# A change to a kernel

A Trainium2 kernel in raw Bass. Each change is traced through the code before it is run; then its result is given, and at the end why.

## The inputs

From the reference program:

~~~python
kernel_name = 'mk_macaron_d1_jaxref_r8_6ac093'
~~~

The reference program's inputs, by name, type and shape:

~~~text
L0_attn_x: float32 [1, 2048, 256]
L0_attn_ln1_w: float32 [256]
L0_attn_ln1_b: float32 [256]
L0_attn_ln2_w: float32 [256]
L0_attn_ln2_b: float32 [256]
L0_attn_time_decay: float32 [256]
L0_attn_time_first: float32 [256]
L0_attn_tmk: float32 [256]
L0_attn_tmv: float32 [256]
L0_attn_tmr: float32 [256]
L0_attn_Wk: float32 [256, 256]
L0_attn_Wv: float32 [256, 256]
L0_attn_Wr: float32 [256, 256]
L0_attn_Wo: float32 [256, 256]
L0_attn_cmk: float32 [256]
L0_attn_cmr: float32 [256]
L0_attn_Wck: float32 [1024, 256]
L0_attn_Wcv: float32 [256, 1024]
L0_attn_Wcr: float32 [256, 256]
L0_ffn_lut: float32 [16]
L0_ffn_gate_idx: int32 [688, 256]
L0_ffn_up_idx: int32 [688, 256]
L0_ffn_down_idx: int32 [256, 688]
~~~

## The kernel

This version passes the check below. Parts that the changes do not touch are left out, as marked.

~~~python
from contextlib import ExitStack
import concourse.bass as bass
from concourse import mybir
P = 128
F32 = mybir.dt.float32
F32R = mybir.dt.float32r
I32 = mybir.dt.int32
ALU = mybir.AluOpType
ACT = mybir.ActivationFunctionType
T, C, I, H = 2048, 256, 688, 1024
EPS = 1e-5
NEG_INF = -1e38
CT = 256
NC = T // CT
TT = CT // P
KC = C // P
W = TT * C
IP = 3
# ... lines 19 to 23 left out
KH = H // P
HP = KH // 2
HID = KH + 2
LUT = 16
PARAMS = ["ln1_w", "ln1_b", "ln2_w", "ln2_b", "time_decay", "time_first", "tmk", "tmv", "tmr", "cmk", "cmr"]
SQUARE = ["Wk", "Wv", "Wr", "Wo", "Wcr"]
LOOP0, LOOP1 = 4, NC
def need(eng, sem, value):
    if isinstance(value, int) and value <= 0:
        return
    eng.wait_ge(sem, value)
def upto(per, index, count):
    if isinstance(count, int) and count <= 0:
        return 0
    return per * (count - 1) + index + 1
def build(nc, x, params, lut, idx_gate, idx_up, idx_down, square, wck, wcv, out):
    with ExitStack() as ctx:
        def sb(name, shape, dt=F32):
            return ctx.enter_context(nc.sbuf_tensor(name, [P, *shape], dt))
        def sem(name):
            return ctx.enter_context(nc.semaphore(name))
        gu = [[ctx.enter_context(nc.psum_tensor(f"gu{i}{j}", [P, 2, CT], F32)) for j in range(2)] for i in range(2)]
        bankA = ctx.enter_context(nc.psum_tensor("bankA", [P, 2, CT], F32))
        bankB = ctx.enter_context(nc.psum_tensor("bankB", [P, 2, CT], F32))
        bankC = ctx.enter_context(nc.psum_tensor("bankC", [P, 2, CT], F32))
        bankT = ctx.enter_context(nc.psum_tensor("bankT", [P, 2, CT], F32))
# ... lines 50 to 56 stand in the diff
        par = sb("par", [len(PARAMS), KC])
        lutb = sb("lutb", [LUT])
        lutd = sb("lutd", [LUT // 2])
        wdec = sb("wdec", [KC])
        upw = sb("upw", [KC])
        nupw = sb("nupw", [KC])
        mhalf, eps, minus = sb("mhalf", [TT]), sb("eps", [TT]), sb("minus", [TT])
        x_in = sb("x_in", [TT, C])
        z03_tok = sb("z03_tok", [TT, C])
        z12_tok = sb("z12_tok", [TT, C])
        z0 = [sb(f"z0{s}", [KC, CT], F32R) for s in ("_hi", "_lo")]
        sil = sb("sil", [2, W])
# ... lines 69 to 80 stand in the diff
        veps = sb("veps", [4, TT])
        rstd = sb("rstd", [4, TT])
        nbias = sb("nbias", [4, TT])
        warm = sb("warm", [TT])
        nmean = sb("nmean", [4, TT])
        veps2, scale2, shift2 = (sb(n, [2, TT]) for n in ("veps2", "scale2", "shift2"))
        DECODE = 2 * KC * I + KI * C + 2 * 8 * W
        region = sb("region", [DECODE])
        mask1 = sb("mask1", [TT, C])
        at = [0]
        def take(*shape):
            n = 1
            for s in shape:
                n *= s
            v = region[:, at[0]:at[0] + n]
            at[0] += n
            if len(shape) == 2:
                v = v.rearrange("p (a b) -> p a b", a=shape[0])
            if len(shape) == 3:
                v = v.rearrange("p (a b c) -> p a b c", a=shape[0], b=shape[1])
            return v
# ... lines 102 to 108 stand in the diff
        at[0] = 0
# ... lines 110 to 116 stand in the diff
        er = take(KC, CT)
        kv_m = take(KC, CT)
        n1 = take(KC, CT)
        n2 = take(KC, CT)
        y = take(TT, C)
        x1k = take(TT, C)
        x2 = take(TT, C)
        x12 = take(TT, C)
        th = take(TT, C)
# ... lines 126 to 140 stand in the diff
        g_ve, g_pw, g_rs = [[sem(f"g_{n}{k}") for k in range(4)] for n in ("ve", "pw", "rs")]
        g_mr = [sem(f"g_mr{k}") for k in range(4)]
        g_y, g_x12, g_x1k = sem("g_y"), sem("g_x12"), sem("g_x1k")
        a_z = [sem(f"a_z{k}") for k in range(4)]
        a_zh = {k: sem(f"a_zh{k}") for k in (0, 3)}
        v_zl = {k: sem(f"v_zl{k}") for k in (0, 3)}
        p_t = [sem(f"p_t{k}") for k in range(4)]
        p_gu, a_sil, v_h, a_hh, g_hl = ([sem(f"{n}{s}") for s in "AC"] for n in ("p_gu", "a_sil", "v_h", "a_hh", "g_hl"))
# ... lines 149 to 160 stand in the diff
        p_cr, a_th = sem("p_cr"), sem("a_th")
        p_ck, a_rl, v_h2, a_h2h, g_h2l = (sem(n) for n in ("p_ck", "a_rl", "v_h2", "a_h2h", "g_h2l"))
        p_cv, v_t3, v_x3 = sem("p_cv"), sem("v_t3"), sem("v_x3")
        def pcol(name, k):
            return par[:, PARAMS.index(name), k:k + 1]
        def flat(t):
            return t[:].rearrange("p a b -> p (a b)") if len(t.shape) == 3 else t
        def ck_bank(p):
            return gu[BANKS[TILES.index(("M", p))]][p % 2]
        TILES = [("M", 0), ("M", 1), ("M", 2), ("M", 3), ("A", 0), ("A", 1), ("A", 2), ("C", 0), ("C", 1), ("C", 2)]
        BANKS = [0, 0, 1, 1, 0, 1, 0, 1, 0, 1]
        SLOTS = [i % 2 for i in range(len(TILES))]
# ... lines 173 to 192 left out
        def wait_slot(eng, slot_of, tile, it, done):
# ... lines 194 to 198 left out
        for p in range(IP):
            c0, c1 = p * 2 * P, min((p + 1) * 2 * P, I)
            whole = [(w_gate[i][:, :, c0:c1], 0, c1 - c0) for i in range(2)]
            slices.append((idx_gu[:, 0, :, c0:c1], [whole], c1 - c0, (l_idx[p][0], 16)))
# ... lines 203 to 205 left out
                parts.append([(w_gate[i][:, :, IFULL + UPROW:], full - c0, c1 - c0) for i in range(2)])
            slices.append((idx_gu[:, 1, :, c0:c1], parts, c1 - c0, (l_idx[p][1], 16)))
        for p in range(IP):
# ... lines 209 to 219 stand in the diff
        block = ctx.enter_context(nc.Block())
        @block.sync
        def _(sp):
            sp.dma_start(lutb[:], lut).then_inc(l_lut, 16)
            def load_x(a):
                need(sp, v_x1, a)
                sp.dma_start(x_in[:], x[bass.ds(a * CT, CT), :].rearrange("(t p) c -> p t c", p=P)).then_inc(s_x, 16)
            for p in range(IP):
                c0, c1 = p * 2 * P, min((p + 1) * 2 * P, I)
                for m, idx in enumerate((idx_gate, idx_up)):
                    sp.dma_start(idx_gu[:, m, :, c0:c1], idx[:, :, c0:c1]).then_inc(l_idx[p][m], 16)
                if p == 0:
                    load_x(0)
                    sp.dma_start(par[:], params).then_inc(l_par, 16)
# ... lines 234 to 241 stand in the diff
                sp.dma_start(raw_cv[k], wcv[:, 2 * k:2 * k + 2]).then_inc(l_raw, 16)
            def store(d):
                sp.wait_ge(v_out, d + 1)
                sp.dma_start(out[bass.ds(d * CT, CT), :].rearrange("(t p) c -> p t c", p=P), out_sb).then_inc(s_out, 16)
# ... lines 246 to 248 left out
            with sp.Fori(LOOP0, LOOP1) as it:
# ... lines 250 to 253 left out
            sp.wait_ge(s_out, 16 * NC)
        @block.tensor
        def _(pe):
            def product(parts, lo_waits, terms):
                for half in range(2):
                    if half == 1:
                        for s, v in lo_waits:
                            pe.wait_ge(s, v)
                    for n, (o, weight, acts, stationary) in enumerate(terms):
                        for w, x in (((0, 0), (1, 0)) if half == 0 else ((0, 1),)):
                            l, m = (weight[w], acts[x]) if stationary == "weight" else (acts[x], weight[w])
                            first = half == 0 and n == 0 and w == 0 and parts[0]
                            last = half == 1 and n == len(terms) - 1 and parts[1]
                            mm = pe.matmul(o, l, m, start=first, stop=last, skip_group_check=True)
                return mm
            def feat(bank, weight, cols, acts):
                return [(bank[:, i, :], [u[:, k, c0:c0 + P] for u in weight], [h[:, k, :] for h in acts], "weight")
                        for i, c0 in enumerate(cols) for k in range(KC)]
            def tok(bank, weight, acts, tiles, rows=P):
# ... lines 273 to 278 stand in the diff
                for t in range(TT):
                    for f in range(KC):
                        mm = pe.transpose(bankT[:, f, t * P:(t + 1) * P], src[:, t, f * P:(f + 1) * P], ident[:])
                mm.then_inc(p_t[k], 1)
            def time_mix(b, j):
                bank, done, free_sem, count = (
# ... lines 285 to 294 stand in the diff
                    pe.wait_ge(a_h2h, upto(HP, g, c + 1))
                    mm = product((g == 0, g == HP - 1), [(g_h2l, upto(HP, g, c + 1))],
                                 tok(bankA, w_cv, hid, [(k, hid_at("M", k)) for k in (2 * g, 2 * g + 1)]))
                mm.then_inc(p_cv, 1)
            def gate_up(tile, c, it):
                s, p = "AC".index(tile[0]), tile[1]
                bank, z = gu[BANKS[TILES.index(tile)]], (z0, z3)[s]
# ... lines 302 to 304 left out
                if p < IP - 1:
                    product((True, True), lo_waits, feat(bank[0], w_gate, cols, z))
                    mm = product((True, True), [], feat(bank[1], w_up, cols, z))
                else:
                    product((True, False), lo_waits, feat(bank[0], w_gate, cols[:1], z))
# ... lines 310 to 312 left out
                    mm = product((True, True), [], feat(bank[1], w_up, cols[:1], z))
                mm.then_inc(p_gu[s], 1)
            def down(s, c, bank, pairs):
                for p in pairs:
                    pe.wait_ge(a_hh[s], upto(IP, p, c + 1))
                    at = [(k, hid_at("AC"[s], k)) for k in (2 * p, 2 * p + 1)]
                    terms = tok(bank, w_down, hid, at) if p < IP - 1 else (
                        tok(bank, w_down, hid, at[:1]) + tok(bank, w_down, hid, at[1:], ILAST))
                    mm = product((p == 0, p == IP - 1), [lo_of("AC"[s], p, c + 1)], terms)
# ... lines 322 to 344 stand in the diff
                              skip_group_check=True)
            def iteration(it, A, B, C_, D):
                a, b, c, d = it, it - 1, it - 2, it - 3
# ... lines 348 to 352 left out
                if B:
                    transposes(1, b, z12_tok, a_xn2, c + 1)
                    if not C_:
                        keep_warm(14, gu[1][1])
# ... lines 357 to 363 stand in the diff
                    transposes(0, a, z03_tok, a_xn1, b + 1)
                if C_:
                    ck(c, 2, it)
# ... lines 367 to 374 stand in the diff
                        pe.wait_ge(a_whi, 2)
                        pe.wait_ge(g_wlo, 2)
                    pe.wait_ge(a_zh[0], a + 1)
# ... lines 378 to 393 left out
                if A:
                    if B:
                        pe.wait_ge(v_n2, b + 1)
                    else:
                        pe.wait_ge(a_whi, NSL - 2)
                        pe.wait_ge(g_wlo, NSL - 2)
# ... lines 400 to 448 left out
        def _(act):
            def split_hi(dst, src):
                return act.copy(dst, src)
            def split_raws(n0, n1):
                act.wait_ge(l_raw, 16 * NRAW)
                for raw, hi, _ in raws[n0:n1]:
                    split_hi(hi, raw).then_inc(a_raw, 1)
            def decode(before, after):
                def leaves_of(n):
                    cols = slices[n][2]
                    act.wait_ge(v_bit, n + 1)
                    need(act, v_sel, 3 * (n - 1))
                    for j in reversed(range(8)):
                        if j == 0:
                            need(act, g_wlo, n - 1)
                        ins = act.activation(leaves[n % 2][:, j, 0:2 * cols], bit0[n % 2][:, 0:2 * cols], ACT.Identity,
                                             bias=lutb[:, 2 * j:2 * j + 1], scale=lutd[:, j:j + 1])
                    ins.then_inc(a_leaf, 1)
                def hi_of(n):
                    _, parts, cols, _ = slices[n]
                    act.wait_ge(v_sel, 3 * (n + 1))
                    for (hi, c0, c1), _ in parts:
                        ins = split_hi(hi, two(leaves[n % 2][:, 0], cols, c0, c1))
                    ins.then_inc(a_whi, 1)
                leaves_of(0)
                before()
# ... lines 475 to 482 stand in the diff
                    if n + 1 in BETWEEN:
                        silu(("A", BETWEEN[n + 1]), 0, 0)
                    if n + 2 < NSL:
                        leaves_of(n + 2)
            def normalise(k, c, dst, src, free):
                act.wait_ge(g_rs[k], c + 1)
                for s, v in free:
                    need(act, s, v)
                scale, shift = (rstd[:, k], nbias[:, k]) if k != 1 else (scale2[:, 1], shift2[:, 1])
                for t in range(TT):
                    ins = act.activation(dst[:, t, :], src[:, t, :], ACT.Identity, bias=shift[:, t:t + 1],
                                         scale=scale[:, t:t + 1])
                ins.then_inc(a_z[k], 1)
            def affine(k, c, xn, cy, done, wn, bn, free):
# ... lines 497 to 501 left out
                for f in range(KC):
                    ins = act.activation(xn[:, f, 1:CT + 1], bankT[:, f, :], ACT.Identity, bias=pcol(bn, f), scale=pcol(wn, f))
                ins.then_inc(done, 1)
            def iteration(it, A, B, C_, D):
                a, b, c, d = it, it - 1, it - 2, it - 3
                if C_:
                    affine(2, c, xn2, a_cy2, a_xn2, "ln2_w", "ln2_b", [(v_cm, upto(2, 1, c))])
                if D:
                    hidden_hi(("C", 2), d, [(p_dn[0], b + 1 if B else NC)])
# ... lines 511 to 518 stand in the diff
                    normalise(0, a, z03_tok, x_in, [(p_t[3], d + 1)])
                if C_:
                    act.wait_ge(p_cr, c + 1)
# ... lines 522 to 529 stand in the diff
                    hidden_hi(("M", 0), c, free)
                if A:
# ... lines 532 to 544 stand in the diff
                    hidden_hi(("M", 3), c, free)
                first = B and not C_
                if A and not first:
                    silu(("A", 0), a, it)
                if B:
                    act.activation(warm[:], mhalf[:], ACT.Exp)
                    act.wait_ge(v_ng, b + 1)
                    need(act, g_dn, b)
# ... lines 553 to 558 left out
                    for f in range(KC):
                        act.activation(ex[:, 2, f], ng[:, f], ACT.Relu, bias=upw[:, f:f + 1], scale=-1.0)
                        ins = act.activation(ex[:, 3, f], ng[:, f], ACT.Relu, bias=nupw[:, f:f + 1])
                    ins.then_inc(a_re, 1)
                    act.wait_ge(a_re, 2 * b + 2)
                    act.activation(ex[:, 2:4], ex[:, 2:4], ACT.Exp, scale=-1.0).then_inc(a_ex, 1)
                    act.wait_ge(p_r, b + 1)
# ... lines 566 to 570 left out
                free = [(p_cv, c + 1)] if C_ else [(p_dn[0], a)]
# ... lines 572 to 575 left out
                if A:
                    hidden_hi(("A", 1), a, free)
                    silu(("A", 2), a, it)
                if C_:
                    act.wait_ge(p_t[3], c + 1)
                    need(act, p_gu[1], upto(IP, IP - 1, c))
# ... lines 582 to 591 stand in the diff
                    silu(("C", 0), c, it)
                    hidden_hi(("C", 0), c, free)
                    silu(("C", 1), c, it)
                if B:
                    normalise(2, b, z12_tok, x2, [(p_t[1], b + 1)])
# ... lines 597 to 606 stand in the diff
                wait_slot(act, SLOTS, tile, it, product_of)
                gate = gu[BANKS[i]][0]
                if tile[1] < IP - 1:
# ... lines 610 to 613 left out
            def relu(c, g, it):
                act.wait_ge(p_ck, upto(HP, g, c + 1))
                wait_slot(act, SLOTS, ("M", g), it, product_of)
                act.activation(sil[:, SLOTS[TILES.index(("M", g))]], flat(ck_bank(g)), ACT.Relu).then_inc(a_rl, 1)
            def hidden_hi(tile, c, free):
                stage, p = tile
                per, ready, done = {"A": (IP, v_h[0], a_hh[0]), "C": (IP, v_h[1], a_hh[1]), "M": (HP, v_h2, a_h2h)}[stage]
                act.wait_ge(ready, upto(per, p, c + 1))
                for fs, fv in free:
# ... lines 623 to 630 stand in the diff
            def before():
                normalise(0, 0, z03_tok, x_in, [])
            def after():
                act.wait_ge(p_t[0], 1)
                split_hi(z0[0][:], bankT[:]).then_inc(a_zh[0], 1)
# ... lines 636 to 642 stand in the diff
            iteration(2, True, True, True, False)
            iteration(3, True, True, True, True)
            with act.Fori(LOOP0, LOOP1) as it:
# ... lines 646 to 650 left out
        def _(dve):
            def lo(dst, whole, hi):
                return dve.tensor_tensor(dst, whole, hi.bitcast(F32), ALU.subtract)
            def prologue():
                dve.wait_ge(l_lut, 16)
                dve.tensor_tensor(lutd[:], lutb[:, 1:LUT:2], lutb[:, 0:LUT:2], ALU.subtract).then_inc(v_lutd, 1)
                dve.wait_ge(g_ident, 2)
            def constants():
                dve.wait_ge(a_dec, 1)
                dve.tensor_scalar(wdec[:], wdec[:], -1.0, None, ALU.mult).then_inc(v_init, 1)
                dve.wait_ge(v_init, 1)
                dve.tensor_tensor(upw[:], wdec[:], par[:, PARAMS.index("time_first"), :], ALU.add).then_inc(v_init, 1)
                dve.wait_ge(v_init, 2)
                dve.tensor_scalar(nupw[:], upw[:], -1.0, None, ALU.mult).then_inc(v_init, 1)
            def decode(before, after):
                def bit(n):
# ... lines 667 to 669 left out
                    dve.tensor_scalar(two(bit0[n % 2], cols), idx, 1, None, ALU.bitwise_and).then_inc(v_bit, 1)
# ... lines 671 to 677 left out
                def choose(n, lev):
# ... lines 679 to 681 left out
                    dve.copy_predicated(tree[:, 0:8:2 * st, 0:2 * cols],
                                        mask_of(n, lev)[:, 0:2 * cols].unsqueeze(1).to_broadcast([P, 4 >> lev, 2 * cols]),
                                        tree[:, st:8:2 * st, 0:2 * cols]).then_inc(v_sel, 1)
# ... lines 685 to 687 left out
                for n in range(NSL):
# ... lines 689 to 699 left out
                    if n + 1 < NSL:
                        take_mask(n + 1, 0)
                    choose(n, 2)
                    if n in BETWEEN:
                        product(("A", BETWEEN[n]), 0, 0)
# ... lines 705 to 715 stand in the diff
                need(dve, a_z[1], a)
                dve.scalar_tensor_tensor(x1[:], bankB[:], 0.5, x_in[:], ALU.mult, ALU.add).then_inc(v_x1, 1)
            def clear():
                dve.wait_ge(v_wlo, 1)
                dve.wait_ge(g_wlo, NSL - 1)
                dve.memset(xn1[:, :, CT:CT + 1], 0.0)
                dve.memset(xn2[:, :, CT:CT + 1], 0.0)
                dve.memset(state[:, 0, :, CT:CT + 1], NEG_INF)
                dve.memset(state[:, 1:3, :, CT:CT + 1], 0.0).then_inc(v_clear, 1)
                dve.wait_ge(v_clear, 1)
            def stats(k, c, src):
                for t in range(TT):
                    ins = dve.bn_stats(st6[:, k, t, :], src[:, t, :])
                ins.then_inc(v_st[k], 1)
# ... lines 730 to 732 left out
                for t in range(TT):
                    ins = dve.bn_aggr(mv[:, k, t, :], st6[:, k, t, :])
                ins.then_inc(v_mv[k], 1)
            def product(tile, c, it):
                s, i = "AC".index(tile[0]), TILES.index(tile)
                dve.wait_ge(a_sil[s], upto(IP, tile[1], c + 1))
                wait_slot(dve, SLOTS, tile, it, lo_of)
                gate, up = gu[BANKS[i]]
                h, g = hval[:, SLOTS[i]], sil[:, SLOTS[i]]
                if tile[1] < IP - 1:
                    dve.tensor_tensor(h, g, flat(up), ALU.mult).then_inc(v_h[s], 1)
                else:
                    dve.tensor_tensor(h[:, 0:CT], g[:, 0:CT], up[:, 0, :], ALU.mult)
                    dve.tensor_tensor(h[0:ILAST, CT:], g[0:ILAST, CT:], gate[UPROW:UPROW + ILAST, 1, :], ALU.mult
                                      ).then_inc(v_h[s], 1)
            def relu_square(c, g, it):
                q = SLOTS[TILES.index(("M", g))]
                dve.wait_ge(a_rl, upto(HP, g, c + 1))
                wait_slot(dve, SLOTS, ("M", g), it, lo_of)
                dve.tensor_tensor(hval[:, q], sil[:, q], flat(ck_bank(g)), ALU.mult).then_inc(v_h2, 1)
            def wkv_state(b):
                dve.tensor_copy(state[:, :, :, 0:1], state[:, :, :, CT:CT + 1]).then_inc(v_cyw, 1)
                dve.wait_ge(v_cyw, b + 1)
                dve.wait_ge(p_k, b + 1)
                for f in range(KC):
                    ins = dve.tensor_tensor_scan(state[:, 0, f, 1:CT + 1], wdec[:, f:f + 1].to_broadcast([P, CT]), bankA[:, f, :],
                                                 state[:, 0, f, 0:1], ALU.add, ALU.max)
                ins.then_inc(v_pp, 1)
                dve.wait_ge(v_pp, b + 1)
                need(dve, a_re, 2 * b)
                for f in range(KC):
                    ins = dve.scalar_tensor_tensor(ng[:, f], state[:, 0, f, 0:CT], wdec[:, f:f + 1], bankA[:, f, :],
                                                   ALU.add, ALU.subtract)
                ins.then_inc(v_ng, 1)
            def wkv_scans(b):
                dve.wait_ge(a_ex, 2 * b + 1)
                dve.wait_ge(p_v, b + 1)
                need(dve, v_at, b)
                dve.tensor_tensor(kv_m, ex[:, 1], bankB[:], ALU.mult).then_inc(v_m, 1)
                dve.wait_ge(v_m, b + 1)
                for f in range(KC):
                    for j, add in ((1, kv_m[:, f]), (2, ex[:, 1, f])):
                        ins = dve.tensor_tensor_scan(state[:, j, f, 1:CT + 1], ex[:, 0, f], add, state[:, j, f, 0:1],
                                                     ALU.mult, ALU.add)
# ... lines 777 to 787 stand in the diff
                dve.tensor_tensor(n1, n1, n2, ALU.add).then_inc(v_n, 1)
            def wkv_sigmoid(b):
                dve.wait_ge(v_n, b + 1)
                dve.wait_ge(g_dn, b + 1)
                dve.wait_ge(a_er, b + 1)
                dve.scalar_tensor_tensor(n2, er, 1.0, kv_m, ALU.add, ALU.mult).then_inc(v_de, 1)
            def wkv_reciprocal(b, f):
                dve.wait_ge(v_de, b + 1)
                dve.reciprocal(kv_m[:, f], n2[:, f]).then_inc(v_rc, 1)
# ... lines 797 to 822 stand in the diff
                    dve.wait_ge(s_x, 16 * (a + 1))
                    stats(0, a, x_in)
                if D:
                    product(("C", 2), d, it - 1)
                if C_:
                    dve.wait_ge(a_xn2, c + 1)
                    need(dve, v_xm, upto(3, 2, c + 1))
                    dve.tensor_tensor(dx, xn2[:, :, 1:CT + 1], xn2[:, :, 0:CT], ALU.subtract).then_inc(v_dx2, 1)
# ... lines 831 to 838 stand in the diff
                    dve.scalar_tensor_tensor(out_sb, bankC[:], 0.5, x3, ALU.mult, ALU.add).then_inc(v_out, 1)
                if B:
                    dve.wait_ge(a_xn1, b + 1)
                    need(dve, v_cm, upto(2, 1, b))
                    dve.tensor_tensor(dx, xn1[:, :, 1:CT + 1], xn1[:, :, 0:CT], ALU.subtract).then_inc(v_dx1, 1)
                    dve.wait_ge(v_dx1, b + 1)
                    tmix_whole(b, 0)
                if C_:
# ... lines 847 to 865 stand in the diff
                if B:
                    wkv_state(b)
                if A and not first:
                    product(("A", 0), a, it)
                if B:
                    wkv_scans(b)
                if C_:
                    dve.wait_ge(p_cv, c + 1)
                    dve.scalar_tensor_tensor(th, th, 1.0, bankA[:], ALU.add, ALU.mult).then_inc(v_t3, 1)
                if B:
                    wkv_new(b)
                if C_:
# ... lines 878 to 880 left out
                    dve.scalar_tensor_tensor(x3, th, 0.5, x12, ALU.mult, ALU.add).then_inc(v_x3, 1)
# ... lines 882 to 894 left out
                if A:
                    product(("A", 1 if first else 2), a, it)
                if C_:
                    dve.wait_ge(a_zh[3], c + 1)
                    lo(z3[1][:], bankT[:], z3[0][:]).then_inc(v_zl[3], 1)
                if B:
                    wkv_reciprocal(b, 1)
# ... lines 902 to 910 stand in the diff
                    residual(a)
                if B:
                    dve.wait_ge(p_wo, b + 1)
                    dve.wait_ge(g_y, b + 1)
                    need(dve, g_x12, c + 1)
                    dve.tensor_tensor(x2, bankA[:], y, ALU.add).then_inc(v_x2, 1)
# ... lines 917 to 923 left out
                if C_:
                    product(("C", 1), c, it)
# ... lines 926 to 929 left out
            def after():
                dve.wait_ge(a_zh[0], 1)
                lo(z0[1][:], bankT[:], z0[0][:]).then_inc(v_zl[0], 1)
# ... lines 933 to 943 stand in the diff
            with dve.Fori(LOOP0, LOOP1) as it:
                iteration(it, True, True, True, True)
# ... lines 946 to 949 left out
        def _(pool):
            def rsqrt(k, c):
                pool.wait_ge(v_mv[k], c + 1)
                need(pool, a_z[k], c)
                pool.tensor_tensor(veps[:, k], mv[:, k, :, 1], eps[:], ALU.add).then_inc(g_ve[k], 1)
                pool.tensor_tensor(nmean[:, k], mv[:, k, :, 0], minus[:], ALU.mult).then_inc(g_mr[k], 1)
# ... lines 956 to 959 left out
                pool.tensor_tensor(nbias[:, k], nmean[:, k], rstd[:, k], ALU.mult).then_inc(g_rs[k], 1)
            def rsqrt_double(c):
# ... lines 962 to 965 left out
                pool.tensor_tensor(veps2[:, 0], var, eps[:], ALU.add).then_inc(g_ve[1], 1)
                pool.tensor_tensor(nmean[:, 1], mean, minus[:], ALU.mult).then_inc(g_mr[1], 1)
                pool.wait_ge(g_ve[1], 3 * c + 1)
                pool.tensor_tensor(veps2[:, 1], veps2[:, 0], eps[:], ALU.mult).then_inc(g_ve[1], 1)
                pool.wait_ge(g_ve[1], 3 * c + 2)
                pool.tensor_tensor(veps2[:, 1], veps2[:, 1], var, ALU.add).then_inc(g_ve[1], 1)
# ... lines 972 to 976 left out
            def hidden_lo(tile, c):
                stage, p = tile
                ready, per = {"A": (a_hh[0], IP), "C": (a_hh[1], IP), "M": (a_h2h, HP)}[stage]
                pool.wait_ge(ready, upto(per, p, c + 1))
                whole = hval[:, SLOTS[TILES.index(tile)]].rearrange("p (a b) -> p a b", a=2)
                pool.tensor_tensor(hid[1][:, hid_pair(tile)], whole, hid[0][:, hid_pair(tile)].bitcast(F32),
                                   ALU.subtract).then_inc(lo_of(stage, p, 1)[0], 1)
            def decode():
                rsqrt(0, 0)
                for n in range(NSL - 1):
                    _, parts, cols, _ = slices[n]
                    pool.wait_ge(a_whi, n + 1)
                    for (hi, c0, c1), (lo_, _, _) in parts:
                        ins = pool.tensor_tensor(lo_, two(leaves[n % 2][:, 0], cols, c0, c1), hi.bitcast(F32), ALU.subtract)
                    ins.then_inc(g_wlo, 1)
                    if n in BETWEEN:
                        hidden_lo(("A", BETWEEN[n]), 0)
            def split_raws(n0, n1):
                for n in range(n0, n1):
                    raw, hi, lo_ = raws[n]
                    pool.wait_ge(a_raw, n + 1)
                    pool.tensor_tensor(lo_, raw, hi.bitcast(F32), ALU.subtract).then_inc(g_raw, 1)
            def iteration(it, A, B, C_, D):
# ... lines 1000 to 1004 left out
                if C_:
# ... lines 1006 to 1009 left out
                    pool.tensor_tensor(x12, x2, x1k, ALU.add).then_inc(g_x12, 1)
                if B:
                    before = c + 1 if isinstance(it, int) else pool.snap(c + 1)
                    pool.wait_ge(g_ident, 2)
                    need(pool, g_x12, before)
                    pool.tensor_scalar(x1k, x1[:], 1.0, 0.0, ALU.mult, ALU.add).then_inc(g_x1k, 1)
                    pool.wait_ge(g_ident, 2)
                    need(pool, v_x2, before)
                    for t in range(TT):
                        ins = pool.tensor_scalar(y[:, t], x1[:, t], scale2[:, 0, t:t + 1], shift2[:, 0, t:t + 1],
# ... lines 1020 to 1026 stand in the diff
                    pool.wait_ge(v_ab, b + 1)
                    pool.wait_ge(a_ex, 2 * b + 2)
                    pool.tensor_tensor(kv_m, ex[:, 2], state[:, 2, :, 0:CT], ALU.mult).then_inc(g_d1, 1)
                    pool.wait_ge(g_d1, b + 1)
                    pool.tensor_tensor(kv_m, kv_m, ex[:, 3], ALU.add).then_inc(g_dn, 1)
# ... lines 1032 to 1053 left out
            pool.wait_ge(g_ident, 1)
            pool.affine_select(out=ident[:], in_=ident[:], compare_op=ALU.not_equal, fill=1.0, base=0,
                               pattern=[[-1, P]], channel_multiplier=1).then_inc(g_ident, 1)
# ... lines 1057 to 1063 stand in the diff
            iteration(2, True, True, True, False)
            iteration(3, True, True, True, True)
            with pool.Fori(LOOP0, LOOP1) as it:
# ... lines 1067 to 1098 left out
~~~

## The check

Each version is built for the chip and then run in the instruction-level simulator with its race detector on. The run must end, and the outputs must be finite and agree with the reference within bounds. A version can fail by a data race, a semaphore race, a deadlock, NaN or inf, wrong values, a read of memory that it has not written, or a refusal by the build. The simulator fills memory that was never written with NaN and refuses most reads of bytes that still belong to an earlier tile.

## Change 1, to the kernel above

~~~diff
--- before.py
+++ after.py
@@ -50,7 +50,7 @@
         w_gate = [sb(f"w_gate{s}", [KC, IFULL + UPROW + ILAST], F32R) for s in ("_hi", "_lo")]
         w_up = [sb(f"w_up{s}", [KC, IFULL], F32R) for s in ("_hi", "_lo")]
         w_down = [sb(f"w_down{s}", [KI, C], F32R) for s in ("_hi", "_lo")]
-        w_sq = [sb(f"w_sq{s}", [len(SQUARE), KC, C], F32R) for s in ("_hi", "_lo")]
+        w_sq = sb("w_sq", [len(SQUARE), KC, C])
         w_ck = [sb(f"w_ck{s}", [KC, H], F32R) for s in ("_hi", "_lo")]
         w_cv = [sb(f"w_cv{s}", [KH, C], F32R) for s in ("_hi", "_lo")]
         ident = sb("ident", [P])
@@ -69,12 +69,13 @@
         hval = sb("hval", [2, W])
         hid = [sb(f"hid{s}", [HID, CT], F32R) for s in ("_hi", "_lo")]
         x1 = sb("x1", [TT, C])
-        EARLY = len(SQUARE) * W + KC * H + KH * C + W
+        EARLY = W + KC * H + KH * C
+        mix = sb("mix", [3, KC, CT])
         with nc.sbuf_tensor("early", [P, EARLY], F32) as early:
             pass
-        mix = [sb(f"mix{s}", [3, KC, CT], F32R) for s in ("_hi", "_lo")]
-        cmix = [sb(f"cmix{s}", [2, KC, CT], F32R) for s in ("_hi", "_lo")]
-        att = [sb(f"att{s}", [KC, CT], F32R) for s in ("_hi", "_lo")]
+        pad = sb("pad", [3 * W])
+        cmix = sb("cmix", [2, KC, CT])
+        cmk = [sb(f"cmk{s}", [KC, CT], F32R) for s in ("_hi", "_lo")]
         z3 = [sb(f"z3{s}", [KC, CT], F32R) for s in ("_hi", "_lo")]
         st6 = sb("st6", [4, TT, 6])
         mv = sb("mv", [4, TT, 2])
@@ -102,7 +103,7 @@
         idx_gu = take(2, KC, I).bitcast(I32)
         idx_dn = take(KI, C).bitcast(I32)
         leaves = [take(8, W), take(8, W)]
-        bit0 = [z12_tok[:].rearrange("p a b -> p (a b)").bitcast(I32), early[:, len(SQUARE) * W:(len(SQUARE) + 1) * W].bitcast(I32)]
+        bit0 = [z12_tok[:].rearrange("p a b -> p (a b)").bitcast(I32), early[:, 0:W].bitcast(I32)]
         mask = [t.rearrange("p a b -> p (a b)").bitcast(I32) for t in (x1[:], mask1[:], z03_tok[:])]
         mask_first = hval[:, 0].bitcast(I32)
         end = at[0]
@@ -110,7 +111,6 @@
         xn1 = take(KC, CT + 1)
         xn2 = take(KC, CT + 1)
         dx = take(KC, CT)
-        xm = take(2, W)
         state = take(3, KC, CT + 1)
         ng = take(KC, CT)
         ex = take(4, KC, CT)
@@ -126,15 +126,14 @@
         x3 = take(TT, C)
         out_sb = take(TT, C)
         assert at[0] <= end
-        raw_sq = [early[:, j * W:(j + 1) * W].rearrange("p (a b) -> p a b", a=KC) for j in range(len(SQUARE))]
-        at_ck, at_cv = (len(SQUARE) + 1) * W, (len(SQUARE) + 1) * W + KC * H
+        at_ck, at_cv = W, W + KC * H
         raw_ck = [early[:, at_ck + k * H:at_ck + (k + 1) * H] for k in range(KC)]
         raw_cv = [early[:, at_cv + k * W:at_cv + (k + 1) * W].rearrange("p (a b) -> p a b", a=2) for k in range(KH // 2)]
-        l_par, l_lut, l_dn, l_raw = (sem(f"l_{n}") for n in ("par", "lut", "dn", "raw"))
+        l_par, l_lut, l_dn, l_sq, l_raw = (sem(f"l_{n}") for n in ("par", "lut", "dn", "sq", "raw"))
         l_idx = [[sem(f"l_{m}{p}") for m in ("gate", "up")] for p in range(IP)]
         s_x, s_out = sem("s_x"), sem("s_out")
         g_ident, g_clear, g_wlo, g_raw = (sem(f"g_{n}") for n in ("ident", "clear", "wlo", "raw"))
-        v_init, v_clear, v_lutd, v_bit, v_sel, v_wlo, v_raw = (sem(f"v_{n}") for n in ("init", "clear", "lutd", "bit", "sel", "wlo", "raw"))
+        v_init, v_clear, v_lutd, v_bit, v_sel, v_wlo = (sem(f"v_{n}") for n in ("init", "clear", "lutd", "bit", "sel", "wlo"))
         v_mask = [sem(f"v_mask{k}") for k in range(3)]
         a_leaf, a_whi, a_dec, a_raw = (sem(f"a_{n}") for n in ("leaf", "whi", "dec", "raw"))
         v_st, v_mv = [[sem(f"v_{n}{k}") for k in range(4)] for n in ("st", "mv")]
@@ -149,12 +148,11 @@
         p_dn = [sem(f"p_dn{s}") for s in "AC"]
         v_x1, v_out = sem("v_x1"), sem("v_out")
         a_cy1, a_xn1, v_dx1 = sem("a_cy1"), sem("a_xn1"), sem("v_dx1")
-        v_xm, a_xmh, v_xml = sem("v_xm"), sem("a_xmh"), sem("v_xml")
+        v_xm = sem("v_xm")
         p_k, p_v, p_r = sem("p_k"), sem("p_v"), sem("p_r")
         v_cyw, v_pp, v_ng, a_er, a_re, a_ex = (sem(n) for n in ("v_cyw", "v_pp", "v_ng", "a_er", "a_re", "a_ex"))
-        v_m, v_ab, v_n1, v_n2, g_d1, v_n, g_dn, v_de, v_rc, v_at, v_atl = (
-            sem(n) for n in ("v_m", "v_ab", "v_n1", "v_n2", "g_d1", "v_n", "g_dn", "v_de", "v_rc", "v_at", "v_atl"))
-        a_ath = sem("a_ath")
+        v_m, v_ab, v_n1, v_n2, g_d1, v_n, g_dn, v_de, v_rc, v_at = (
+            sem(n) for n in ("v_m", "v_ab", "v_n1", "v_n2", "g_d1", "v_n", "g_dn", "v_de", "v_rc", "v_at"))
         p_wo, v_x2 = sem("p_wo"), sem("v_x2")
         a_cy2, a_xn2, v_dx2 = sem("a_cy2"), sem("a_xn2"), sem("v_dx2")
         v_cm, a_cmh, v_cml = sem("v_cm"), sem("a_cmh"), sem("v_cml")
@@ -209,11 +207,9 @@
             parts = [[(w_down[i][:, 2 * p:2 * p + 2, :], 0, C) for i in range(2)]]
             slices.append((idx_dn[:, 2 * p:2 * p + 2, :], parts, C, (l_dn, 32)))
         NSL = len(slices)
-        raws = [(raw_sq[j], w_sq[0][:, j], w_sq[1][:, j]) for j in range(len(SQUARE))]
-        raws += [(raw_ck[k], w_ck[0][:, k], w_ck[1][:, k]) for k in range(KC)]
+        raws = [(raw_ck[k], w_ck[0][:, k], w_ck[1][:, k]) for k in range(KC)]
         raws += [(raw_cv[k], w_cv[0][:, 2 * k:2 * k + 2], w_cv[1][:, 2 * k:2 * k + 2]) for k in range(KH // 2)]
-        NRAW, NSQ = len(raws), len(SQUARE)
-        POOL_SQ = 2
+        NRAW = len(raws)
         BETWEEN = {4: 0, 6: 1, 7: 2}
         def two(t, cols, c0=0, c1=None):
             return t[:, 0:2 * cols].rearrange("p (k c) -> p k c", k=2)[:, :, c0:c1]
@@ -234,8 +230,7 @@
             sp.wait_ge(g_clear, 1)
             sp.dma_start(idx_dn[:, 0:KI - 1], idx_down[0:(KI - 1) * P].rearrange("(k p) c -> p k c", p=P)).then_inc(l_dn, 16)
             sp.dma_start(idx_dn[0:ILAST, KI - 1], idx_down[(KI - 1) * P:I]).then_inc(l_dn, 16)
-            for j in range(len(SQUARE)):
-                sp.dma_start(raw_sq[j], square[:, j]).then_inc(l_raw, 16)
+            sp.dma_start(w_sq[:], square).then_inc(l_sq, 16)
             for k in range(KC):
                 sp.dma_start(raw_ck[k], wck[:, k]).then_inc(l_raw, 16)
             for k in range(KH // 2):
@@ -273,6 +268,12 @@
                 return [(bank[:, t, :], [u[0:rows, kw, :] for u in weight],
                          [h[0:rows, ka, t * P:(t + 1) * P] for h in acts], "acts")
                         for kw, ka in tiles for t in range(TT)]
+            def whole_product(terms):
+                for n, (o, l, m) in enumerate(terms):
+                    mm = pe.matmul(o, l, m, start=n == 0, stop=n == len(terms) - 1, skip_group_check=True)
+                return mm
+            def whole_tok(bank, weight, acts):
+                return [(bank[:, t, :], acts[:, k, t * P:(t + 1) * P], weight[:, k, :]) for k in range(KC) for t in range(TT)]
             def transposes(k, c, src, free_sem, free_count):
                 pe.wait_ge(a_z[k], c + 1)
                 need(pe, free_sem, free_count)
@@ -285,10 +286,10 @@
                     (bankA, p_k, a_th, b),
                     (bankB, p_v, v_x1, b + 1),
                     (bankC, p_r, v_out, b - 1))[j]
-                pe.wait_ge(a_xmh, upto(3, j, b + 1))
+                pe.wait_ge(v_xm, upto(3, j, b + 1))
                 need(pe, free_sem, count)
-                product((True, True), [(v_xml, upto(3, j, b + 1))],
-                        feat(bank, [w[:, j] for w in w_sq], (0, P), [h[:, j] for h in mix])).then_inc(done, 1)
+                whole_product([(bank[:, i, :], w_sq[:, j, k, i * P:(i + 1) * P], mix[:, j, k, :])
+                               for i in range(KC) for k in range(KC)]).then_inc(done, 1)
             def cv(c, free_sem, count):
                 pe.wait_ge(free_sem, count)
                 for g in range(HP):
@@ -322,23 +323,20 @@
                 if pairs[-1] == IP - 1:
                     mm.then_inc(p_dn[s], 1)
             def att_out(b, free_sem, count):
-                pe.wait_ge(a_ath, b + 1)
+                pe.wait_ge(v_at, b + 1)
                 pe.wait_ge(free_sem, count)
-                product((True, True), [(v_atl, b + 1)], tok(bankA, [w[:, 3] for w in w_sq], att, [(k, k) for k in range(KC)])
-                        ).then_inc(p_wo, 1)
+                whole_product(whole_tok(bankA, w_sq[:, 3], n1)).then_inc(p_wo, 1)
             def cr(c):
-                pe.wait_ge(a_cmh, upto(2, 0, c + 1))
+                pe.wait_ge(v_cm, upto(2, 0, c + 1))
                 pe.wait_ge(v_x2, c + 1)
-                product((True, True), [(v_cml, upto(2, 0, c + 1))],
-                        tok(bankA, [w[:, 4] for w in w_sq], [h[:, 0] for h in cmix], [(k, k) for k in range(KC)])
-                        ).then_inc(p_cr, 1)
+                whole_product(whole_tok(bankA, w_sq[:, 4], cmix[:, 0])).then_inc(p_cr, 1)
             def ck(c, g, it):
                 if g == 0:
-                    pe.wait_ge(a_cmh, upto(2, 1, c + 1))
+                    pe.wait_ge(a_cmh, c + 1)
                 if g % 2 == 0:
                     wait_slot(pe, BANKS, ("M", g), it, product_of)
-                product((True, True), [(v_cml, upto(2, 1, c + 1))] if g == 0 else [],
-                        feat(ck_bank(g), w_ck, (2 * g * P, (2 * g + 1) * P), [h[:, 1] for h in cmix])).then_inc(p_ck, 1)
+                product((True, True), [(v_cml, c + 1)] if g == 0 else [],
+                        feat(ck_bank(g), w_ck, (2 * g * P, (2 * g + 1) * P), cmk)).then_inc(p_ck, 1)
             def keep_warm(count, bank):
                 for _ in range(count):
                     pe.matmul(bank[:, 0, :], w_gate[0][:, 0, 0:P], w_gate[0][:, 1, 0:CT], start=True, stop=True,
@@ -357,7 +355,7 @@
                 if C_:
                     cr(c)
                     if C_ and not D:
-                        pe.wait_ge(g_raw, POOL_SQ + NRAW - NSQ)
+                        pe.wait_ge(g_raw, NRAW)
                     ck(c, 0, it)
                     ck(c, 1, it)
                 if A:
@@ -367,8 +365,7 @@
                     ck(c, 3, it)
                 if B:
                     if B and not C_:
-                        pe.wait_ge(g_raw, POOL_SQ)
-                        pe.wait_ge(v_raw, NSQ - POOL_SQ)
+                        pe.wait_ge(l_sq, 16)
                     time_mix(b, 0)
                 if A:
                     if A and not B:
@@ -475,8 +472,6 @@
                 leaves_of(1)
                 after()
                 for n in range(NSL):
-                    if n == NSL - 1:
-                        split_raws(0, NSQ)
                     hi_of(n)
                     if n in BETWEEN:
                         hidden_hi(("A", BETWEEN[n]), 0, [])
@@ -511,8 +506,9 @@
                 if B:
                     normalise(1, b, z12_tok, x1, [(p_t[2], c + 1)])
                 if C_:
-                    mix_hi(cmix, c, 0, 2, v_cm, a_cmh, p_cr, c)
-                    mix_hi(cmix, c, 1, 2, v_cm, a_cmh, p_ck, HP * c)
+                    act.wait_ge(v_cm, upto(2, 1, c + 1))
+                    need(act, p_ck, HP * c)
+                    split_hi(cmk[0][:], cmix[:, 1]).then_inc(a_cmh, 1)
                 if B:
                     affine(1, b, xn1, a_cy1, a_xn1, "ln1_w", "ln1_b", [(v_xm, upto(3, 2, b))])
                 if A:
@@ -522,8 +518,6 @@
                     need(act, v_x3, c)
                     act.activation(th, bankA[:], ACT.Tanh, scale=0.5).then_inc(a_th, 1)
                     relu(c, 0, it)
-                if B:
-                    mix_hi(mix, b, 0, 3, v_xm, a_xmh, p_k, b)
                 free = [(p_dn[0], b + 1 if B else NC), (p_dn[1], d + 1)]
                 if C_:
                     relu(c, 1, it)
@@ -532,13 +526,9 @@
                     act.wait_ge(p_t[0], a + 1)
                     need(act, p_gu[0], upto(IP, IP - 1, a))
                     split_hi(z0[0][:], bankT[:]).then_inc(a_zh[0], 1)
-                if B:
-                    mix_hi(mix, b, 1, 3, v_xm, a_xmh, p_v, b)
                 if C_:
                     relu(c, 2, it)
                     hidden_hi(("M", 1), c, free)
-                if B:
-                    mix_hi(mix, b, 2, 3, v_xm, a_xmh, p_r, b)
                 if C_:
                     relu(c, 3, it)
                     hidden_hi(("M", 2), c, free)
@@ -582,10 +572,6 @@
                     split_hi(z3[0][:], bankT[:]).then_inc(a_zh[3], 1)
                 if A and not first:
                     hidden_hi(("A", 2), a, free)
-                if B:
-                    act.wait_ge(v_at, b + 1)
-                    need(act, p_wo, b)
-                    split_hi(att[0][:], n1).then_inc(a_ath, 1)
                 if first:
                     hidden_hi(("A", 2), a, free)
                 if C_:
@@ -597,10 +583,6 @@
                 if C_:
                     hidden_hi(("C", 1), c, free)
                     silu(("C", 2), c, it)
-            def mix_hi(operand, c, j, per, ready, done, free_sem, count):
-                act.wait_ge(ready, upto(per, j, c + 1))
-                need(act, free_sem, count)
-                split_hi(operand[0][:, j], xm3(j % 2)).then_inc(done, 1)
             def silu(tile, c, it):
                 s, i = "AC".index(tile[0]), TILES.index(tile)
                 act.wait_ge(p_gu[s], upto(IP, tile[1], c + 1))
@@ -623,8 +605,6 @@
                     need(act, fs, fv)
                 whole = hval[:, SLOTS[TILES.index(tile)]].rearrange("p (a b) -> p a b", a=2)
                 split_hi(hid[0][:, hid_pair(tile)], whole).then_inc(done, 1)
-            def xm3(j):
-                return xm[:, j].rearrange("p (a b) -> p a b", a=2)
             act.wait_ge(l_lut, 16)
             act.activation(warm[:], lutb[:, 0:TT], ACT.Identity)
             act.wait_ge(v_lutd, 1)
@@ -636,7 +616,7 @@
                 act.wait_ge(l_par, 16)
                 act.activation(wdec[:], par[:, PARAMS.index("time_decay"), :], ACT.Exp).then_inc(a_dec, 1)
             decode(before, after)
-            split_raws(NSQ, NRAW)
+            split_raws(0, NRAW)
             act.wait_ge(v_clear, 1)
             act.wait_ge(v_init, 3)
             iteration(1, True, True, False, False)
@@ -705,11 +685,6 @@
                 dve.wait_ge(a_whi, NSL)
                 (hi, _, _), (lo_, _, _) = slices[NSL - 1][1][0]
                 lo(lo_, two(leaves[(NSL - 1) % 2][:, 0], slices[NSL - 1][2]), hi).then_inc(v_wlo, 1)
-            def split_squares(n0, n1):
-                for n in range(n0, n1):
-                    raw, hi, lo_ = raws[n]
-                    dve.wait_ge(a_raw, n + 1)
-                    lo(lo_, raw, hi).then_inc(v_raw, 1)
             def residual(a):
                 dve.wait_ge(p_dn[0], a + 1)
                 need(dve, g_x1k, a)
@@ -777,11 +752,11 @@
                 ins.then_inc(v_ab, 1)
             def wkv_new(b):
                 dve.wait_ge(a_ex, 2 * b + 2)
-                need(dve, v_atl, b)
-                need(dve, a_ath, b)
+                need(dve, v_at, b)
                 dve.tensor_tensor(n2, ex[:, 3], bankB[:], ALU.mult).then_inc(v_n2, 1)
             def wkv_old(b):
                 dve.wait_ge(v_ab, b + 1)
+                need(dve, p_wo, b)
                 dve.tensor_tensor(n1, ex[:, 2], state[:, 1, :, 0:CT], ALU.mult).then_inc(v_n1, 1)
             def wkv_sum(b):
                 dve.wait_ge(v_n1, b + 1)
@@ -797,26 +772,24 @@
             def wkv_ratio(b):
                 dve.wait_ge(v_rc, KC * (b + 1))
                 dve.tensor_tensor(n1, n1, kv_m, ALU.mult).then_inc(v_at, 1)
-            def mix_whole(src, j, name, free, done):
-                for s, v in free:
-                    need(dve, s, v)
+            def mix_whole(dst, src, name):
                 for f in range(KC):
-                    ins = dve.scalar_tensor_tensor(xm[:, j % 2, f * CT:(f + 1) * CT], dx[:, f], pcol(name, f),
-                                                   src[:, f, 0:CT], ALU.mult, ALU.add)
-                ins.then_inc(done, 1)
-            def mix_lo(operand, c, j, per, whole, hi, done):
-                dve.wait_ge(whole, upto(per, j, c + 1))
-                dve.wait_ge(hi, upto(per, j, c + 1))
-                lo(operand[1][:, j], xm[:, j % 2].rearrange("p (a b) -> p a b", a=2), operand[0][:, j]).then_inc(done, 1)
+                    ins = dve.scalar_tensor_tensor(dst[:, f], dx[:, f], pcol(name, f), src[:, f, 0:CT], ALU.mult, ALU.add)
+                return ins
             def cmix_whole(c, j):
-                n = upto(3, 2 - j, c + 1)
-                mix_whole(xn2, j, ("cmr", "cmk")[j], [(v_xml, n), (a_xmh, n)], v_cm)
+                if j == 0:
+                    need(dve, p_cr, c)
+                else:
+                    need(dve, a_cmh, c)
+                    need(dve, v_cml, c)
+                mix_whole(cmix[:, j], xn2, ("cmr", "cmk")[j]).then_inc(v_cm, 1)
+            def cmk_lo(c):
+                dve.wait_ge(v_cm, upto(2, 1, c + 1))
+                dve.wait_ge(a_cmh, c + 1)
+                lo(cmk[1][:], cmix[:, 1], cmk[0][:]).then_inc(v_cml, 1)
             def tmix_whole(b, j):
-                if j < 2:
-                    free = [(v_cml, upto(2, j, b)), (a_cmh, upto(2, j, b))]
-                else:
-                    free = [(v_xml, upto(3, 0, b + 1)), (a_xmh, upto(3, 0, b + 1))]
-                mix_whole(xn1, j, ("tmk", "tmv", "tmr")[j], free, v_xm)
+                need(dve, (p_k, p_v, p_r)[j], b)
+                mix_whole(mix[:, j], xn1, ("tmk", "tmv", "tmr")[j]).then_inc(v_xm, 1)
             def iteration(it, A, B, C_, D):
                 a, b, c, d = it, it - 1, it - 2, it - 3
                 if A:
@@ -831,8 +804,7 @@
                     dve.wait_ge(v_dx2, c + 1)
                     cmix_whole(c, 0)
                     cmix_whole(c, 1)
-                    mix_lo(cmix, c, 0, 2, v_cm, a_cmh, v_cml)
-                    mix_lo(cmix, c, 1, 2, v_cm, a_cmh, v_cml)
+                    cmk_lo(c)
                 if D:
                     dve.wait_ge(p_dn[1], d + 1)
                     need(dve, s_out, 16 * d)
@@ -847,19 +819,15 @@
                     relu_square(c, 0, it)
                 if B:
                     tmix_whole(b, 1)
-                    mix_lo(mix, b, 0, 3, v_xm, a_xmh, v_xml)
                 if C_:
                     relu_square(c, 1, it)
                 if A:
                     dve.wait_ge(a_zh[0], a + 1)
                     lo(z0[1][:], bankT[:], z0[0][:]).then_inc(v_zl[0], 1)
                 if B:
-                    mix_lo(mix, b, 1, 3, v_xm, a_xmh, v_xml)
                     tmix_whole(b, 2)
                 if C_:
                     relu_square(c, 2, it)
-                if B:
-                    mix_lo(mix, b, 2, 3, v_xm, a_xmh, v_xml)
                 if C_:
                     relu_square(c, 3, it)
                 first = B and not C_
@@ -902,9 +870,6 @@
                     wkv_ratio(b)
                 if first:
                     product(("A", 2), a, it)
-                if B:
-                    dve.wait_ge(a_ath, b + 1)
-                    lo(att[1][:], n1, att[0][:]).then_inc(v_atl, 1)
                 if C_:
                     product(("C", 0), c, it)
                 if A and not first:
@@ -933,11 +898,9 @@
             decode(before, after)
             constants()
             clear()
-            split_squares(POOL_SQ, POOL_SQ + 1)
             residual(0)
             dve.wait_ge(v_x1, 1)
             stats(1, 0, x1)
-            split_squares(POOL_SQ + 1, NSQ)
             iteration(1, True, True, False, False)
             iteration(2, True, True, True, False)
             iteration(3, True, True, True, True)
@@ -1020,7 +983,7 @@
                                                  ALU.mult, ALU.add)
                     ins.then_inc(g_y, 1)
                     if B and not C_:
-                        split_raws(NSQ, NRAW)
+                        split_raws(0, NRAW)
                     first = not C_
                     if A and not first:
                         hidden_lo(("A", 0), a)
@@ -1057,7 +1020,6 @@
             pool.wait_ge(v_lutd, 1)
             pool.wait_ge(g_ident, 2)
             decode()
-            split_raws(0, POOL_SQ)
             rsqrt_double(0)
             pool.wait_ge(v_clear, 1)
             iteration(1, True, True, False, False)
~~~

### Trace

1. Hunks in order.
   - `w_sq` becomes one F32 tensor.
   - `EARLY` shrinks. `mix` becomes a single F32 tensor placed before `early`. `pad`, `cmix` and `cmk` now overlie `early`, and `att` is gone.
   - `bit0[1]` moves to `early[:, 0:W]`.
   - `xm` leaves the region, so every later view in it shifts.
   - The raw views are renumbered.
   - Semaphores: `l_sq` is new; `v_raw`, `a_xmh`, `v_xml`, `v_atl` and `a_ath` go.
   - `raws` loses the squares.
   - SP loads `w_sq` with one DMA.
   - PE gains `whole_product` and `whole_tok`; `time_mix`, `att_out`, `cr`, `ck` and their waits change.
   - ACT loses `mix_hi`, the `att` split and the square splits, and gains the `cmk` split.
   - DVE loses `split_squares` and `mix_lo`, gains `cmk_lo`, and the frees of `mix`, `cmix`, `n1` and `n2` change.
   - Pool runs `split_raws(0, NRAW)` only in the first B iteration.

2. Layout of `early`, in floats. `EARLY` = 512 + 2048 + 2048 = 4608. The tensors behind it are `pad` 1536 + `cmix` 1024 + `cmk` 1024 + `z3` 1024 = 4608, so `st6` starts exactly where the raw bytes end. `pad` covers `bit0[1]` (0..512) and `raw_ck[0]` (512..1536). `cmix` covers `raw_ck[1]`. `cmk` covers `raw_cv[0..1]` and `z3` covers `raw_cv[2..3]`. `mix` is allocated while `early` is not yet placed, so it shares nothing with it. `w_sq` loses 2560 floats, `early` loses 2560, and `mix` adds 1536 outside: the total falls.

3. Can DVE write `cmix` at it=2 while Pool or ACT still reads `raw_ck[1]`? Pool runs `split_raws(0, NRAW)` in it=1, after `g_y` and before the `kv_m` product that increments `g_dn`. In it=1, DVE's `wkv_sigmoid` does `dve.wait_ge(g_dn, b + 1)` with b=0. These are elementwise operations in which each Q7 core serves its own 16 partitions of every instruction in turn, so the completed `g_dn` instruction has every core past the splits. Each Pool split waited `a_raw` n+1, so ACT's read is earlier too, and ACT's `l_raw` wait covers the DMA. `cmk[0]` on ACT waits `v_cm` 2c+2, which comes after that DVE wait. The overlay is ordered.

4. The region. The new positions are `xn1` 0, `xn2` 514, `dx` 1028, `state` 1540, `ng` 3082, `ex` 3594, `er` 5642, `kv_m` 6154, `n1` 6666, `n2` 7178, `y` 7690, `x1k` 8202. The decode views are `idx_gu` 0..2752, `idx_dn` 2752..4288, `leaves[0]` 4288..8384 and `leaves[1]` 8384..12480. So `y` now lies on `leaves[0]`, which the last slice (n=8) uses. Does Pool write it too soon? `lo` of slice 8 raises `v_wlo`; `clear` waits it together with `g_wlo` 8, then raises `v_clear`. Pool does `pool.wait_ge(v_clear, 1)` before `iteration(1...)`, and ACT waits `v_clear` as well. `hi_of(8)` on ACT lies behind the `a_whi` NSL wait. Every reader of `leaves` is finished by then.

5. Raw counts. NRAW = 2 + 4 = 6. SP issues six `l_raw` DMAs, giving 96, and ACT waits for 96, the complete total. `a_raw` reaches 6, `g_raw` reaches 6, and PE waits `g_raw` NRAW at it=2 before its first `ck`. The tuple lengths match: five `l_` names, six `v_` names, ten in the `v_m` list.

6. `w_sq`. `square[:, j]` formerly filled a `[P, KC, C]` view, so `square` matches `[P, 5, KC, C]`. It is one DMA, on its own semaphore. PE waits `l_sq` 16 at it=1 before `time_mix(b, 0)`. The readers `time_mix`, `att_out` and `cr` are all on PE; `cr` first runs at it=2, and `att_out(0)` needs `v_at` 1, which needs `p_k`. No read comes before the full 16.

7. Products. In `time_mix`, i=0,k=0 has start=True and clears the bits of the whole bank (`[P, 2, 256]` F32 = 2048 bytes). Then i=0,k=1 adds, i=1,k=0 meets clear bits and overwrites, and i=1,k=1 adds. In `whole_tok`, (k0,t0) starts, (k0,t1) overwrites, and the k1 pair adds. The Trainium skill's PSUM page describes this: one `first_mm` clears the bank, and later groups on disjoint columns overwrite first. Stationary and moving roles equal the old `feat` and `tok` orders. Both operands are F32, 128 stationary columns and 256 moving, output in PSUM: legal, and full precision replaces the hi/lo pair.

8. `mix` reuse. `tmix_whole(b, j)` first needs `(p_k, p_v, p_r)[j]` ≥ b. At b=0 there is nothing to wait for; at b=1 it needs 1, the product of the preceding iteration; at b=7 it needs 7. PE waits `v_xm` 3b+j+1: 1, 2, 3 at b=0, and 22, 23, 24 at b=7. DVE raises it in the order j=0, 1, 2. Write and read exclude each other.

9. `cmix` and `cmk`. Row 0 needs `p_cr` c before its write, and PE reads it after `v_cm` 2c+1. Row 1 needs `a_cmh` c and `v_cml` c, which are its two readers. `cmk[0]` needs `p_ck` 4c. `cmk_lo` writes `cmk[1]` with no explicit `p_ck` wait: could `ck` of c-1 still be reading it? It waits `a_cmh` c+1, and that instruction was issued only after ACT's `need(act, p_ck, HP * c)`. The order passes through ACT. `ck` waits `a_cmh` c+1 and `v_cml` c+1.

10. `n1` is now read directly by `att_out`. Writers are `wkv_old`, the sum and the ratio; `wkv_old` needs `p_wo` b and the others follow it. PE waits `v_at` b+1, which the ratio raises last. For `n2`, the old frees `v_atl` and `a_ath` are replaced by `v_at` b: the reciprocals read `n2`, the ratio waits `v_rc` for both, so `v_at` comes after them. `kv_m` still has `need(dve, v_at, b)` in `wkv_scans`.

11. Waits that went with the removed blocks. ACT no longer waits `v_at` or `v_xm` in those places. Its later write of `ex[:, 2:4]` follows `v_ng` b+1 and `g_dn` b, both after DVE's preceding iteration; `er` follows `p_r` b+1, which PE reaches only after `v_xm` of this iteration. PSUM frees stay: `a_th` for `bankA`, `v_x1` for `bankB`, `v_out` for `bankC`, `v_x2` in `cr`, and the passed semaphore in `att_out`. Lines 553 to 558 are left out and get no weight.

12. A cycle? `cmk_lo` waits ACT's split, which sits where the old `mix_hi` pair stood and needs only `v_cm`, raised earlier on DVE, and `p_ck` of the past iteration. The new needs `p_k`, `p_v`, `p_r`, `p_cr` and `p_wo` all name the preceding iteration. ACT's square split inside `decode` is gone, and its raw split waits only DMAs. Nothing waits forward.

13. Weighing: no fault was found. The riskiest new access is the direct read of `n1` by PE; `need(dve, p_wo, b)` and `pe.wait_ge(v_at, b + 1)` close it. Next is the shifted overlay, closed by `v_clear` and `g_dn`. The forecast is that the version passes; the remaining risk is a use of a removed name in lines left out.

Verdict before the run: it passes the check (chance of passing: 88 in 100).

### Result

The version passed the check. It also gave the right result on a Trainium2 chip.

## Why change 1 passed

A near version failed with a data race:

~~~text
RaceCondition: Single-core race (core 0)
WRITE(mix) without proper synchronization with prior op READ(early) which is Pool instruction #43, but this WRITE is only synchronized with Pool instructions through #35.
Prior Instruction I-4244 :  PL TensorTensor wait:S[a_raw]>=1 out=[dt.float32r@w_ck_lo_set:[[2048, 128], [1, 1024]]] in=[dt.float32@early_set+512:[[4608, 128], [1, 1024]], dt.float32@w_ck_hi_set:[[2048, 128], [1, 1024]]] op=AluOpType.subtract  update:S[g_raw]++1
[cut]
~~~

From that version to this one:

~~~diff
--- before.py
+++ after.py
@@ -71,7 +71,8 @@
         x1 = sb("x1", [TT, C])
         EARLY = W + KC * H + KH * C
+        mix = sb("mix", [3, KC, CT])
         with nc.sbuf_tensor("early", [P, EARLY], F32) as early:
             pass
-        mix = sb("mix", [3, KC, CT])
+        pad = sb("pad", [3 * W])
         cmix = sb("cmix", [2, KC, CT])
         cmk = [sb(f"cmk{s}", [KC, CT], F32R) for s in ("_hi", "_lo")]
~~~

The place most likely to break is where `mix` sits. With `EARLY = W + KC * H + KH * C` and `at_ck, at_cv = W, W + KC * H`, `raw_ck[0]` is `early` floats 512 to 1536. DVE writes `mix` for b=0 with no Pool wait in `tmix_whole`: `need(dve, (p_k, p_v, p_r)[j], b)` returns at 0. Pool reads `raw_ck[0]` only after `g_y` of that same iteration, through `split_raws(0, NRAW)`.

The line that keeps this right is `mix = sb("mix", [3, KC, CT])` standing before the `early` block, so `mix` has its own bytes. `pad = sb("pad", [3 * W])` fills the vacated 1536 floats and holds `cmix` and what follows at their offsets.

In the near version `mix` stood after the block, on floats 0 to 1536. The message fits: a Pool subtract with `wait:S[a_raw]>=1` reads `early_set+512`, 1024 wide, which is `raw_ck[0]`. The write was synchronised through Pool #35 only, not #43; likely row 1 or 2 of `mix`.

In the original kernel the two-part `mix` took 3072 floats, exactly the five squares plus `bit0[1]`, and `raw_ck` began at 3072. The rule, that the first write to overlaid bytes must be synchronised with their last reader, comes from the message; the offsets come from the code.

The trace in hindsight. Step 2 decided it: `mix` shares nothing with `early`, and `pad` covers `raw_ck[0]`. Step 3 rightly orders the remaining overlay of `cmix` through `g_dn`. It misnames the instruction: the `kv_m` product raises `g_d1`, and the add after it raises `g_dn`; the order is the same.

Step 11 is false where it says "`v_ng` b+1 and `g_dn` b, both after DVE's preceding iteration". Value b of `g_dn` is raised by Pool during that iteration, and DVE itself waits for it in `wkv_sigmoid`. Only `v_ng` b+1 gives the order, and it suffices.

The `er` part of step 11 rests partly on left-out lines. The pass settles step 13's doubt that unseen lines use a removed name. Step 13 ranks `n1` as riskiest; the near version broke at `mix`.

To carry over. When a change shrinks a staging area that later tensors overlay, recompute each overlay's offsets. For each first write, find the semaphore path from the last reader of those bytes, since a tensor that used to cover finished data may now cover data still being read.
